# A change to a kernel

A Trainium2 kernel in raw Bass for eight cores. Each change is traced through the code before it is run; then its result is given, and at the end why.

## The inputs

The reference program's inputs, by name, type and shape, before any split over the cores:

~~~text
x: float32 [32, 56, 128]
ctx_768: float32 [32, 1500, 96]
g_xattn: float32 [1]
g_ffn: float32 [1]
L0_xattn_Wq: float32 [128, 128]
L0_xattn_bq: float32 [128]
L0_xattn_Wk: float32 [96, 128]
L0_xattn_bk: float32 [128]
L0_xattn_Wv: float32 [96, 128]
L0_xattn_bv: float32 [128]
L0_xattn_Wo: float32 [128, 128]
L0_xattn_bo: float32 [128]
L0_ffn_Wg: float32 [128, 8]
L0_ffn_bg: float32 [8]
L0_ffn_W1: float32 [8, 128, 512]
L0_ffn_b1: float32 [8, 512]
L0_ffn_W2: float32 [8, 512, 128]
L0_ffn_b2: float32 [8, 128]
~~~

## The kernel

This version passes the check below. Parts that the changes do not touch are left out, as marked.

~~~python
from contextlib import ExitStack
import numpy as np
import concourse.bass as bass
from concourse import mybir
F32 = mybir.dt.float32
F32R = mybir.dt.float32r
ALU = mybir.AluOpType
ACT = mybir.ActivationFunctionType
AX_X = mybir.AxisListType.X
NCORES = 8
P = 128
BATCHES, NQ, D = 32, 56, 128
NK, KD = 1500, 96
HEADS = 16
NE, HID = 8, 512
B = BATCHES // NCORES
TILES = 2
TP = B * NQ // TILES
TOK = B * NQ
HD = D // HEADS
QUADS = 4
QH = HEADS // QUADS
QR = QH * HD
SL = HID // P
NU = NE * SL
KEY_COLS = {"wk": D, "ident": P}
QUERY_COLS = {"wq": D, "bq": 1, "head_mask": HEADS, "quad_mask": QH, "wv": D}
LATER_COLS = {"gate_in": 2, "bo": D, "wo": D, "wg": NE, "bg": NE, "b1": NU, "b2": D, "lower": NE * NE}
def columns(table):
    at, found = 0, {}
    for name, width in table.items():
        found[name] = (at, at + width)
        at += width
    return found, at
KEY_AT, KEY_W = columns(KEY_COLS)
QUERY_AT, QUERY_W = columns(QUERY_COLS)
LATER_AT, LATER_W = columns(LATER_COLS)
def gated_xattn_moe(nc, x, ctxT_in, key_in, query_in, later_in, W1, W2, out):
    CR = KD + 1
    SCALE = float(HD) ** -0.5
    LN_EPS, GATE_EPS = 1e-5, 1e-12
    EULER = float(np.e)
    KT = 12
    KP = NK // KT
    GT = 4
    NG = KT // GT
    CK = GT * KP
    HQ = HEADS * NQ
    HALF = HQ // 2
    QN = QH * NQ
    SR = 3 * QR
    KS = SR + 1
    MT = HQ // P
    MN = MT * NG
    MH = -(-HALF // P)
    PAIRS = HEADS // 2
    PQ = 2 * NQ
    VW = 32
    VC = 2 * HD + 1
    J, R = 4, 2
    TOP = 2
    SLOTS = 5
    STEPS = 2 * KT
    GROUP = 6
    LAG = 2 * SLOTS
    SB, MB = 3, 3
    EARLY = 7
    SECOND_MAX = [(m, m + 1, g) for g in range(NG) for m in range(MH, MT)]
    MAX_JOBS = [[(m, m + 2, g) for g in range(NG) for m in range(0, MH, 2)] + SECOND_MAX]
    MAX_JOBS += [[(m, m + 1, g) for g in range(NG) for m in range(MH)] + SECOND_MAX] * (B - 1)
    FRONT = [("max", 0, 0), ("query", 1), ("max", 0, 1), ("key", 0, 2), ("max", 0, 2), ("value", 0, 0),
             ("max", 0, 3), ("select",), ("max", 0, 4), ("value", 0, 1), ("max", 0, 5), ("value", 0, 2),
             ("key", 1, 0), ("row", 0, 0), ("key", 1, 1)]
    KEYS_BY_ACT = 2
    FRONT_BANKS = {("key", 0, 0): "pv", ("key", 0, 1): "second", ("key", 0, 2): "pv", ("value", 0, 1): "pv",
                   ("key", 1, 0): "first", ("key", 1, 1): "pv"}
    WARM, WARM_COLS = 6, 208
    WORK = [
        ("m", "mv", "mm", "mvm", "", "m", "mk", "mmm", "wr", "cm", "", "mmv", "m", "cm", "mckm", "m", "wmm",
         "k", "m", "mm", "wr", "mm", "m", "k"),
        ("", "mm", "mwm", "", "mvmm", "", "", "mv", "mc", "c", "mmwrm", "mm", "", "kmc", "", "m", "wm", "m",
         "km", "mm", "", "rmw", "", "k"),
        ("m", "mm", "vmw", "mv", "m", "mm", "r", "wa", "m", "", "d", "mm", "pm", "wm", "", "v", "mm", "", "v",
         "", "wy", "rm", "", "m"),
        ("tm", "ml", "", "w", "mm", "", "m", "mw", "g", "gg", "hr", "h", "g", "w", "g", "h", "", "h", "", "h",
         "", "s", "whb", "h")]
    GW = SL * TP
    GATE_STEPS = 16
    FIRST_PAIRS = len(MAX_JOBS[0]) - len(SECOND_MAX)
    assert KT * KP == NK and MT * P == HQ and TILES * TP == TOK and TP == 2 * NQ
    with ExitStack() as stack:
        def sb(name, shape, dt=F32):
            return stack.enter_context(nc.sbuf_tensor(name, shape, dt))
        def psum(name, shape):
            return stack.enter_context(nc.psum_tensor(name, shape, F32))
        def sem(name):
            return stack.enter_context(nc.semaphore(name))
        work_ps = psum("work_ps", [P, SB + MB, 512])
        scores_ps, max_ps = work_ps[:, 0:SB], work_ps[:, SB:SB + MB]
        pv_ps = psum("pv_ps", [P, 512])
        misc_ps = psum("misc_ps", [P, 512])
        key_w = sb("key_w", [P, KEY_W])
        query_w = sb("query_w", [P, QUERY_W])
        later = sb("later", [P, LATER_W])
        def part_of(packed, table, name):
            return packed[:, table[name][0]:table[name][1]]
        wk_rows, ident = part_of(key_w, KEY_AT, "wk")[0:CR], part_of(key_w, KEY_AT, "ident")
        wq, bq_c, head_mask, quad_mask, wv = (part_of(query_w, QUERY_AT, n) for n in QUERY_COLS)
        wv_rows = wv[0:CR]
        gate_in, bo_b, wo, wg, bg_b, b1_cols, b2_rows, lower = (
# ... lines 111 to 123 left out
        q_full = sb("q_full", [P, TOK])
        q_round = sb("q_round", [P, TOK], F32R)
# ... lines 126 to 139 left out
        select = key_l[1][:].rearrange("p t k -> p (t k)")[:, 0:5 * QUADS * QR].rearrange(
            "p (g k r) -> p g k r", g=QUADS, k=5)
# ... lines 142 to 149 left out
        prob = [prob_all[0:KP, k] for k in range(SLOTS)]
        warm = prob_all[:, 0, 0:512]
        acc = sb("acc", [P, R, 2, TP])
        den_inv = sb("den_inv", [TP, HEADS])
        heads = sb("heads", [TP, D])
        headsT = sb("headsT", [P, TP])
        x_bo = sb("x_bo", [TP, TILES, D])
        x1 = sb("x1", [TP, TILES, D])
        xn2 = sb("xn2", [TP, D])
        x2T = sb("x2T", [P, TOK])
        w1 = sb("w1", [P, NE, HID])
        w2 = sb("w2", [P, NE, HID])
        gelu = [ctx_gelu[:].rearrange("p (e q) -> p e q", e=NE),
                val_gelu[:].rearrange("p (e q) -> p e q", e=NE)]
        gatesT = sb("gatesT", [P, TOK])
        x_out = sb("x_out", [TP, TILES, D])
        logit = sb("logit", [TP, NE])
        lexp = sb("lexp", [TP, NE])
        gates_all = sb("gates_all", [TP, TILES, P])
        rank = sb("rank", [TP, NE])
        lmax = sb("lmax", [TP, 1])
        lsum = sb("lsum", [TP, 1])
        cmp_gt = sb("cmp_gt", [TP, NE, NE])
        cmp_eq = sb("cmp_eq", [TP, NE, NE])
        table_warm = sb("table_warm", [P, 1])
        x_loaded = sem("x_loaded")
        key_w_loaded = sem("key_w_loaded")
        query_w_loaded = sem("query_w_loaded")
        later_loaded = sem("later_loaded")
        ctx_loaded = [sem(f"ctx_loaded{k}") for k in range(2)]
        ctx_part = [sem(f"ctx_part{g}") for g in range(NG)]
        ctx_ones_loaded = sem("ctx_ones_loaded")
        w1_loaded = sem("w1_loaded")
        w2_loaded = sem("w2_loaded")
        k_copied = [[sem(f"k{k}_half{n}_copied") for n in range(2)] for k in range(2)]
        k_part_copied = [sem(f"k_part{g}_copied") for g in range(NG)]
        out_stored = sem("out_stored")
        consts_ready = sem("consts_ready")
        first_ones_ready = sem("first_ones_ready")
        ones_copied = sem("ones_copied")
        val_ones_ready = sem("val_ones_ready")
# ... lines 191 to 200 left out
        ln_rstd = [sem(f"ln{n}_rstd") for n in (1, 2)]
        ln_done = [sem(f"ln{n}_done") for n in (1, 2)]
        xn_transposed = sem("xn_transposed")
        xnT_copied = sem("xnT_copied")
        q_projected = sem("q_projected")
        q_copied = [sem(f"q_tile{t}_copied") for t in range(TILES)]
        q_selected = sem("q_selected")
        q_mix_copied = sem("q_mix_copied")
        q_rounded = sem("q_rounded")
# ... lines 210 to 212 left out
        q_quad_ready = sem("q_quad_ready")
# ... lines 214 to 217 left out
        k_projected = sem("k_projected")
        first_h_ready = sem("first_h_ready")
# ... lines 220 to 256 left out
        def units_of(b):
            return STEPS * (b + 1)
        kinds = {
            "m": [("max", b, i) for b in range(B) for i in range(len(MAX_JOBS[b]))][FIRST_PAIRS:],
            "r": [("row", b, n) for b in range(B) for n in range(2)][1:],
            "k": [("key", b, g) for b in range(B) for g in range(NG)][NG + 2:],
            "v": [("value", b, g) for b in range(B) for g in range(NG)][NG:],
            "w": [("weigh", k) for k in range(len(units) // GROUP - 1)],
            "h": [("hidden", e) for e in range(EARLY)],
            "c": [("round", b, g) for b in range(2, B) for g in range(NG)],
            "g": [("gate", i) for i in range(3, GATE_STEPS, 3)],
            "a": [("acc",)], "d": [("heads",)], "p": [("project",)], "y": [("apply",)], "t": [("tokens",)],
            "l": [("logits",)], "s": [("gates",)], "b": [("biases",)]}
        taken = {letter: iter(jobs) for letter, jobs in kinds.items()}
        steps = {(b, step): [next(taken[letter]) for letter in WORK[b][step]]
                 for b in range(B) for step in range(STEPS)}
        def jobs_after(u):
            return steps[units[u][0], u % STEPS]
        order = [("key", 0, 0), ("key", 0, 1)] + FRONT
        for u in range(len(units)):
            order += jobs_after(u)
        max_order = [job[1:] for job in order if job[0] == "max"]
        assert all(order.count(job) == 1 for jobs in kinds.values() for job in jobs)
        late = list(range(EARLY, NE))
        def rows_of(b):
            return 2 * (b + 1)
        def read_of(job):
            if job[0] == "key":
                return k_full_ready, NG * job[1] + job[2] + 1
            if job[0] == "value":
                return val_copied, NG * job[1] + job[2] + 1
            if job[0] == "row":
                return rows_placed, 2 * job[1] + job[2] + 1
            return {"acc": (heads_ready, 1), "heads": (headsT_copied, 1), "project": (x1_ready, 1),
                    "tokens": (x2T_ready, 1), "logits": (gate_step, 1), "gates": (gates_copied, 1),
                    "biases": (biases_added, 1)}[job[0]]
        def max_size(b, i):
            return MAX_JOBS[b][i][1] - MAX_JOBS[b][i][0]
        def maxes_before(b):
            return sum(len(jobs) for jobs in MAX_JOBS[:b])
# ... lines 297 to 299 left out
        for job, k in max_at.items():
            if max_size(*job) == 2:
                max_slot[job] = SB - 1 + 2 * (k % 2)
            else:
                max_slot[job] = SB + singles % MB
                singles += 1
            used = range(max_slot[job], max_slot[job] + max_size(*job))
# ... lines 307 to 311 left out
        for job in order:
# ... lines 313 to 316 left out
        def bank_of(job):
            return {"misc": misc_ps, "pv": pv_ps, "first": scores_ps[:, 0], "second": scores_ps[:, 1]}[FRONT_BANKS.get(job, "misc")]
        def x_bank(t):
            return misc_ps[:, t * TP:(t + 1) * TP]
        def query_bank(t):
            return scores_ps[:, 0, 0:TP] if t == 0 else misc_ps[:, TOK:TOK + TP]
        def max_banks(b, i):
            return work_ps[:, max_slot[b, i]:max_slot[b, i] + max_size(b, i), 0:CK]
        def keys_copied(b, n):
            return k_copied[b % 2][n], 16 * 3 * (QUADS // 2) * (b // 2 + (n == 1 or b % 2 == 1))
        def prob_of(u):
            return prob[u // 2 % SLOTS][:, u % 2 * HALF:(u % 2 + 1) * HALF]
        def second_bank(k):
            return work_ps[0:TP, (2, 5, 3, 4)[k] if k < 4 else 5 - k % 2, 0:D]
        def hidden_bank(t, e):
            return max_ps[:, e % MB] if t == 0 else work_ps[:, e % 4]
        block = stack.enter_context(nc.Block())
        @block.sync
        def _(sp):
            def load_ctx(b):
                if b == 3:
                    sp.wait_ge(k_projected, NG * 2)
                    sp.wait_ge(val_done, NG * 2)
                sp.dma_start(ctxT[b % 2][0:KD], ctxT_in[b][0:KD].rearrange("c (t p) -> c t p", p=KP)
                             ).then_inc(ctx_loaded[b % 2], 16)
            def load_ctx_ones(k):
                sp.dma_start(ctxT[k][KD:CR], ctxT_in[k][KD:CR].rearrange("c (t p) -> c t p", p=KP)
                             ).then_inc(ctx_ones_loaded, 16)
            def copy_key_rows(b, g, tiles, copied):
                for n, part in enumerate((key_h[b % 2], key_l[b % 2], key_h[b % 2])):
                    sp.dma_start(keys[n * QR:(n + 1) * QR, b % 2, g, tiles].bitcast(F32),
                                 part[g * QR:(g + 1) * QR, tiles].bitcast(F32)).then_inc(copied, 16)
            def copy_keys(b):
                sp.wait_ge(k_l_ready, NG * (b + 1))
                for g in range(QUADS):
                    if b >= 2 and g % 2 == 0:
                        sp.wait_ge(scored, STEPS * (b - 2) + KT * (g // 2 + 1))
                    copy_key_rows(b, g, slice(0, KT), k_copied[b % 2][g // 2])
            def load_weights(src, dst, quarter, loaded):
                experts = slice(2 * quarter, 2 * quarter + 2)
                sp.dma_start(dst[:, experts], src[:, experts]).then_inc(loaded, 16)
            sp.dma_start(x_nat[:], x).then_inc(x_loaded, 16)
            for g in range(NG):
                sp.dma_start(ctxT[0][0:KD, GT * g:GT * g + GT],
                             ctxT_in[0][0:KD, g * CK:(g + 1) * CK].rearrange("c (t p) -> c t p", p=KP)
                             ).then_inc(ctx_part[g], 16)
                if g == 0:
                    for k in range(2):
                        load_ctx_ones(k)
            sp.dma_start(later[:], later_in).then_inc(later_loaded, 16)
            load_ctx(1)
            sp.wait_ge(first_ones_ready, 2)
            for k, first in ((0, 2), (1, 0), (1, 2)):
                sp.dma_start(keys[SR:KS, k, first:first + 2].bitcast(F32), keys[SR:KS, 0, 0:2].bitcast(F32)
                             ).then_inc(ones_copied, 16)
            for g in range(NG):
                sp.wait_ge(k_l_ready, g + 1)
                for quad in range(QUADS // 2):
                    copy_key_rows(0, quad, slice(GT * g, GT * g + GT), k_part_copied[g])
            for quad in range(QUADS // 2, QUADS):
                copy_key_rows(0, quad, slice(0, KT), k_copied[0][1])
            copy_keys(1)
            load_ctx(3)
            copy_keys(2)
            for n in range(4):
                load_weights(W1, w1, n, w1_loaded)
            copy_keys(3)
            for n in range(4):
                load_weights(W2, w2, n, w2_loaded)
            for t in range(TILES):
                sp.wait_ge(summed, NE * (t + 1))
                sp.dma_start(out[:, t], x_out[:, t]).then_inc(out_stored, 16)
            sp.wait_ge(out_stored, 16 * TILES)
        @block.gpsimd
        def _(pool):
            def root(n, t):
                pool.wait_ge(ln_eps[n], t + 1)
                nc.gpsimd.tensor_tensor(out=rstd[n][:, t:t + 1], in0=var_eps[n][:, t:t + 1], in1=minus_half[:, t:t + 1],
                                        op=ALU.pow).then_inc(ln_rstd[n], 1)
            def spread_heads(b, n):
                tokens = slice(b * NQ, (b + 1) * NQ)
                heads8 = slice(n * HEADS // 2, (n + 1) * HEADS // 2)
                if b >= 2:
                    pool.wait_ge(max_reduced, maxes_before(b - 1))
                nc.gpsimd.tensor_tensor(
                    out=q_h[b % 2][:, heads8, :],
                    in0=q_full[:, tokens].rearrange("p (a q) -> p a q", a=1).to_broadcast([P, HEADS // 2, NQ]),
                    in1=head_mask[:, heads8].rearrange("p (h a) -> p h a", a=1).to_broadcast([P, HEADS // 2, NQ]),
                    op=ALU.mult).then_inc(q_h_ready, 1)
            def spread_quads(b):
                tokens = slice(b * NQ, (b + 1) * NQ)
                if b >= 2:
                    pool.wait_ge(scored, units_of(b - 2))
                else:
                    pool.wait_ge(q_mix_copied, QUADS // 2)
                for g in range(QUADS):
                    last = nc.gpsimd.tensor_tensor(
                        out=q_quad[b % 2][0:3 * QR, g].rearrange("p (h q) -> p h q", q=NQ),
                        in0=q_mix[:, g:g + 1, tokens].to_broadcast([3 * QR, QH, NQ]),
                        in1=quad_mask[0:3 * QR].rearrange("p (h a) -> p h a", a=1).to_broadcast([3 * QR, QH, NQ]),
                        op=ALU.mult)
                last.then_inc(q_quad_ready, 1)
            def gate_exponentials(t):
                pool.wait_ge(gate_step, GATE_STEPS * t + 3)
                nc.gpsimd.tensor_tensor(out=lexp[:], in0=euler[:], in1=logit[:], op=ALU.pow).then_inc(gate_exp, 1)
            def value_ones(k):
                nc.gpsimd.memset(val[k][:, :, :, HD * 2:VC], 1.0).then_inc(val_ones_ready, 1)
            def split_high(b, g):
                i = NG * b + g
                pool.wait_ge(k_full_ready, i + 1)
                if b >= 2 and g == 0:
                    for n in range(b == 2, 2):
                        pool.wait_ge(*keys_copied(b - 2, n))
                    for part_copied in k_part_copied:
                        pool.wait_ge(part_copied, 16 * 3 * QUADS // 2)
                    pool.wait_ge(max_reduced, maxes_before(b - 1))
                nc.gpsimd.tensor_tensor(out=key_h[b % 2][:, GT * g:GT * g + GT].rearrange("c t p -> c (t p)"),
                                        in0=key_full[:, i % NG], in1=zero[:].to_broadcast([P, CK]), op=ALU.add
                                        ).then_inc(k_h_ready, 1)
            def split_low(b, g):
                i = NG * b + g
                tiles = slice(GT * g, GT * g + GT)
                if b < KEYS_BY_ACT:
                    pool.wait_ge(first_h_ready, i + 1)
                    pool.wait_ge(k_full_ready, i + 1)
                else:
                    pool.wait_ge(k_h_ready, i - NG * KEYS_BY_ACT + 1)
                nc.gpsimd.tensor_tensor(out=key_l[b % 2][:, tiles].rearrange("c t p -> c (t p)"),
                                        in0=key_full[:, i % NG],
                                        in1=key_h[b % 2][:, tiles].rearrange("c t p -> c (t p)").bitcast(F32),
                                        op=ALU.subtract).then_inc(k_l_ready, 1)
            def ctx_low(b, g):
                i = NG * (b - 2) + g
                pool.wait_ge(ctx_h_ready, i + 1)
                if i >= 2:
                    pool.wait_ge(k_projected, 2 * NG + i - 1)
                nc.gpsimd.tensor_tensor(out=ctx_l[:, i % 2],
                                        in0=ctxT[b % 2][:, GT * g:GT * g + GT].rearrange("c t p -> c (t p)"),
                                        in1=ctx_h[:, i % 2].bitcast(F32), op=ALU.subtract).then_inc(ctx_l_ready, 1)
            nc.gpsimd.memset(warm, 0.0).then_inc(warm_ready, 1)
            nc.gpsimd.memset(minus_half[:], -0.5).then_inc(consts_ready, 1)
            nc.gpsimd.memset(euler[:], EULER).then_inc(consts_ready, 1)
            nc.gpsimd.memset(zero[:], 0.0).then_inc(consts_ready, 1)
            nc.gpsimd.memset(gates_all[:], 0.0).then_inc(consts_ready, 1)
            nc.gpsimd.memset(select.bitcast(F32), 0.0).then_inc(select_zeros_ready, 1)
            nc.gpsimd.memset(neg_max[:].bitcast(F32), 0.0).then_inc(neg_zeros_ready, 1)
            pool.wait_ge(consts_ready, 4)
            for t in range(TILES):
                root(0, t)
            pool.wait_ge(query_w_loaded, 16)
            value_ones(0)
            value_ones(1)
            pool.wait_ge(q_copied[0], 1)
            spread_heads(0, 1)
            split_low(0, 0)
            split_low(0, 1)
            pool.wait_ge(q_rounded, 1)
            nc.gpsimd.tensor_tensor(out=q_low[:], in0=q_full[:], in1=q_round[:].bitcast(F32), op=ALU.subtract
                                    ).then_inc(q_split, 1)
            split_low(0, 2)
            spread_quads(0)
            spread_heads(1, 0)
            for g in range(NG):
                split_low(1, g)
            nc.gpsimd.tensor_tensor(out=wk_h[:], in0=wk_rows, in1=zero[0:CR].to_broadcast([CR, D]), op=ALU.add
                                    ).then_inc(wk_h_ready, 1)
            pool.wait_ge(wk_h_ready, 1)
            nc.gpsimd.tensor_tensor(out=wk_l[:], in0=wk_rows, in1=wk_h[:].bitcast(F32), op=ALU.subtract
                                    ).then_inc(wk_l_ready, 1)
            spread_heads(1, 1)
            ctx_low(2, 0)
            spread_quads(1)
            ctx_low(2, 1)
            for n in range(2):
                spread_heads(2, n)
            split_high(2, 0)
            split_low(2, 0)
            ctx_low(2, 2)
            for g in range(1, NG):
                split_high(2, g)
                split_low(2, g)
            spread_quads(2)
            ctx_low(3, 0)
            ctx_low(3, 1)
            for n in range(2):
                spread_heads(3, n)
            split_high(3, 0)
            split_low(3, 0)
            ctx_low(3, 2)
            for g in range(1, NG):
                split_high(3, g)
                split_low(3, g)
            pool.wait_ge(bo_ready, 1)
            nc.gpsimd.tensor_tensor(out=x_bo[:], in0=x_nat[:],
                                    in1=bo_gated[:].rearrange("p (a d) -> p a d", a=1).to_broadcast([TP, TILES, D]),
                                    op=ALU.add).then_inc(x_bo_ready, 1)
            spread_quads(3)
            for t in range(TILES):
                root(1, t)
                gate_exponentials(t)
        @block.scalar
        def _(act):
            act.dma_start(key_w[:], key_in).then_inc(key_w_loaded, 16)
            act.dma_start(query_w[:], query_in).then_inc(query_w_loaded, 16)
            def key_job(b, g):
                i = NG * b + g
                bank = bank_of(("key", b, g))
                act.wait_ge(k_projected, i + 1)
                if b < KEYS_BY_ACT:
                    nc.scalar.activation(key_h[b][:, GT * g:GT * g + GT],
                                         bank[:, 0:CK].rearrange("c (t p) -> c t p", p=KP),
                                         ACT.Copy).then_inc(first_h_ready, 1)
                    if i == 0:
                        copy_xnT(1)
                if b >= 1:
                    act.wait_ge(k_l_ready, i - NG + 1)
                nc.scalar.activation(key_full[:, i % NG], bank[:, 0:CK], ACT.Copy).then_inc(k_full_ready, 1)
            def copy_xnT(t):
                act.wait_ge(xn_transposed, t + 1)
                nc.scalar.activation(xnT[:, t * TP:(t + 1) * TP], x_bank(t), ACT.Copy
                                     ).then_inc(xnT_copied, 1)
            def row_job(b, n):
                first, end = ((0, MH), (MH, MT))[n]
                act.wait_ge(max_transposed, 2 * b + n + 1)
                if b >= 2:
                    act.wait_ge(scored, units_of(b - 2))
                nc.scalar.activation(q_quad[b % 2][SR:KS].rearrange("p g n -> p (g n)")[:, first * P:end * P],
                                     misc_ps[0:KS - SR, 0:(end - first) * P], ACT.Copy).then_inc(rows_placed, 1)
            def round_ctx(b, g):
                i = NG * (b - 2) + g
                act.wait_ge(ctx_loaded[b % 2], 16 * ((b + 1) // 2))
                if i >= 2:
                    act.wait_ge(k_projected, 2 * NG + i - 1)
                nc.scalar.activation(ctx_h[:, i % 2], ctxT[b % 2][:, GT * g:GT * g + GT].rearrange("c t p -> c (t p)"),
                                     ACT.Copy).then_inc(ctx_h_ready, 1)
            def value_job(b, g):
                act.wait_ge(val_done, NG * b + g + 1)
                nc.scalar.activation(val[b % 2][:, GT * g:GT * g + GT, :, 0:2 * HD],
                                     bank_of(("value", b, g))[0:KP].rearrange("k (t p d) -> k t p d", t=GT, d=2 * HD),
                                     ACT.Copy).then_inc(val_copied, 1)
            def finish_acc(b):
                act.wait_ge(pv_done, units_of(b))
                if b == 2:
                    act.wait_ge(acc_transposed, 1)
                half = slice((b % 2) * NQ, (b % 2 + 1) * NQ)
                nc.scalar.activation(acc[:].rearrange("p r a q -> p (r a) q")[:, :, half],
                                     pv_ps[:, 0:R * PQ].rearrange("p (n q) -> p n q", q=NQ),
                                     ACT.Copy).then_inc(acc_copied, 1)
            def do(job):
                if job[0] == "key":
                    key_job(*job[1:])
                elif job[0] == "value":
                    value_job(*job[1:])
                elif job[0] == "row" and job[1] >= 1:
                    row_job(*job[1:])
                elif job[0] == "round":
                    round_ctx(*job[1:])
                elif job[0] == "weigh" and GROUP * (job[1] + 1) % STEPS == 0:
                    finish_acc(GROUP * (job[1] + 1) // STEPS - 1)
            act.wait_ge(key_w_loaded, 16)
            act.wait_ge(select_zeros_ready, 1)
            ident_quads = ident.rearrange("p (g a r) -> p g a r", g=QUADS, a=1)
            nc.scalar.activation(select[:, :, 0:2], ident_quads.to_broadcast([P, QUADS, 2, QR]), ACT.Copy)
            nc.scalar.activation(select[:, :, 4:5], ident_quads, ACT.Copy).then_inc(select_ready, 1)
            nc.scalar.activation(ident_r[:], ident, ACT.Copy).then_inc(ident_ready, 1)
            copy_xnT(0)
            key_job(0, 0)
            key_job(0, 1)
            act.wait_ge(q_projected, 2)
            nc.scalar.activation(q_full[:, TP:TOK], query_bank(1), ACT.Identity, bias=bq_c
                                 ).then_inc(q_copied[1], 1)
            for t in range(TILES):
                act.wait_ge(q_copied[t], 1)
            nc.scalar.activation(q_round[:], q_full[:], ACT.Copy).then_inc(q_rounded, 1)
            for job in FRONT:
                if job == ("select",):
                    act.wait_ge(q_selected, 1)
                    for a in range(QUADS // 2):
                        nc.scalar.activation(q_mix[:, 2 * a:2 * a + 2],
                                             scores_ps[0:SR, a, 0:2 * TOK].rearrange("p (g q) -> p g q", g=2),
                                             ACT.Copy).then_inc(q_mix_copied, 1)
                do(job)
                if job == ("value", 0, NG - 1):
                    act.wait_ge(k_projected, NG)
                    act.dma_start(ctxT[0][0:KD], ctxT_in[2][0:KD].rearrange("c (t p) -> c t p", p=KP)
                                  ).then_inc(ctx_loaded[0], 16)
            for u, (b, t, n) in enumerate(units):
                step = u % STEPS
                act.wait_ge(scored, u + 1)
                if u >= LAG:
                    act.wait_ge(pv_done, u - LAG + 1)
                nc.scalar.activation(prob_of(u), scores_ps[0:KP, u % SB, 0:HALF], ACT.Exp, scale=SCALE
                                     ).then_inc(exp_done, 1)
                if u == 1:
                    act.wait_ge(later_loaded, 16)
                    nc.scalar.activation(gate_tanh[:], gate_in, ACT.Tanh).then_inc(tanh_ready, 1)
                for job in jobs_after(u):
                    do(job)
            nc.scalar.activation(table_warm[:], gate_tanh[:, 0:1], ACT.Gelu)
            def gelu_pair(n):
                act.wait_ge(hidden_kept, 2 * n + 2)
                nc.scalar.activation(gelu[0][:, 2 * n:2 * n + 2], gelu[0][:, 2 * n:2 * n + 2], ACT.Gelu
                                     ).then_inc(gelu_done, 1)
            def gelu_second(e):
                if e % 2:
                    act.wait_ge(hidden_kept, NE + e // 2 + 1)
                    nc.scalar.activation(gelu[1][:, e], gelu[1][:, e], ACT.Gelu).then_inc(gelu_done, 1)
                else:
                    act.wait_ge(hidden_done, NE + e + 1)
                    for sl in range(SL):
                        units = slice(sl * TP, (sl + 1) * TP)
# ... lines 628 to 635 left out
        def _(dve):
# ... lines 637 to 643 left out
            def norm_apply(n, t, dst, src):
                dve.wait_ge(ln_rstd[n], t + 1)
                nc.vector.tensor_scalar(dst, src, mean_var[n][:, t, 0:1], rstd[n][:, t:t + 1],
                                        ALU.subtract, ALU.mult).then_inc(ln_done[n], 1)
            def max_job(b, i):
                m0, m1, g = MAX_JOBS[b][i]
# ... lines 650 to 665 left out
            def place_row(n):
                first, end = ((0, MH), (MH, MT))[n]
                dve.wait_ge(max_transposed, n + 1)
                nc.vector.tensor_copy(q_quad[0][SR:KS].rearrange("p g n -> p (g n)")[:, first * P:end * P],
                                      misc_ps[0:KS - SR, 0:(end - first) * P]).then_inc(rows_placed, 1)
            def finish_acc():
                dve.wait_ge(pv_done, len(units))
                half = slice((B - 1) % 2 * NQ, ((B - 1) % 2 + 1) * NQ)
                nc.vector.tensor_copy(acc[:].rearrange("p r a q -> p (r a) q")[:, :, half],
                                      pv_ps[:, 0:R * PQ].rearrange("p (n q) -> p n q", q=NQ)).then_inc(acc_copied, 1)
            def denominators(t):
                dve.wait_ge(acc_transposed, t + 1)
                nc.vector.reciprocal(den_inv[:].rearrange("q (n a) -> q n a", a=1),
                                     misc_ps[0:TP, :].rearrange("q (n w) -> q n w", w=VW)[:, :, 2 * HD:2 * HD + 1]
                                     ).then_inc(den_ready, 1)
# ... lines 681 to 690 left out
            def copy_headsT(t):
                dve.wait_ge(heads_transposed, t + 1)
                nc.vector.tensor_copy(headsT[:], misc_ps[:, 0:TP]).then_inc(headsT_copied, 1)
# ... lines 694 to 700 left out
            def copy_tokens(t):
                dve.wait_ge(x2_transposed, t + 1)
                nc.vector.tensor_copy(x2T[:, t * TP:(t + 1) * TP], misc_ps[:, 0:TP]).then_inc(x2T_ready, 1)
# ... lines 704 to 750 left out
            def copy_gates(t):
                dve.wait_ge(gates_transposed, t + 1)
                nc.vector.tensor_copy(gatesT[:, t * TP:(t + 1) * TP], misc_ps[:, 0:TP]).then_inc(gates_copied, 1)
            def add_biases(t):
                dve.wait_ge(biases_done, t + 1)
                nc.vector.tensor_tensor(x_out[:, t], misc_ps[0:TP, 0:D], x1[:, t], ALU.add).then_inc(biases_added, 1)
# ... lines 757 to 773 left out
            def scale_bias():
                dve.wait_ge(tanh_ready, 1)
                nc.vector.tensor_scalar(bo_gated[:], bo_b[0:TP], gate_tanh[0:TP, 0:1], None, ALU.mult
                                        ).then_inc(bo_ready, 1)
            def do(job):
                if job[0] == "max":
                    max_job(*job[1:])
                elif job[0] == "row" and job[1] == 0:
                    place_row(job[2])
                elif job[0] == "hidden":
                    keep_hidden(0, job[1])
                elif job[0] == "acc":
                    denominators(0)
                    normalise(0)
                elif job[0] == "heads":
                    copy_headsT(0)
                elif job[0] == "project":
                    residual(0)
                elif job[0] == "apply":
                    norm_apply(1, 0, xn2[:], x1[:, 0])
                elif job[0] == "tokens":
                    copy_tokens(0)
                elif job[0] == "logits":
                    for i in range(3):
                        gate(0, i)
                elif job[0] == "gate":
                    for i in range(job[1], min(GATE_STEPS, job[1] + 3)):
                        gate(0, i)
                elif job[0] == "gates":
                    copy_gates(0)
                elif job[0] == "biases":
                    add_biases(0)
# ... lines 806 to 810 left out
            for t in range(TILES):
                norm_apply(0, t, xn[:, t], x_nat[:, t])
            dve.wait_ge(q_projected, 1)
            nc.vector.tensor_scalar(q_full[:, 0:TP], query_bank(0), bq_c, None, ALU.add
                                    ).then_inc(q_copied[0], 1)
            dve.wait_ge(q_copied[0], 1)
            heads8 = slice(0, HEADS // 2)
            nc.vector.tensor_tensor(
# ... lines 819 to 861 left out
        def _(pe):
            mm = nc.tensor.matmul
            def claim(job):
                if bank_wait[job] is not None:
                    pe.wait_ge(*bank_wait[job])
                return bank_of(job)
            def key_job(b, g):
                bank = claim(("key", b, g))
                if b == 0:
                    pe.wait_ge(ctx_part[g], 16)
                    if g == 0:
                        pe.wait_ge(ctx_ones_loaded, 32)
                elif b == 1 and g == 0:
                    pe.wait_ge(ctx_loaded[1], 16)
                if b < 2:
                    mm(bank[:, 0:CK], wk_rows, ctxT[b % 2][:, GT * g:GT * g + GT], start=True, stop=True
                       ).then_inc(k_projected, 1)
                else:
                    i = NG * (b - 2) + g
                    pe.wait_ge(wk_l_ready, 1)
                    pe.wait_ge(ctx_h_ready, i + 1)
                    mm(bank[:, 0:CK], wk_h[:], ctx_h[:, i % 2], start=True, stop=False)
                    mm(bank[:, 0:CK], wk_l[:], ctx_h[:, i % 2], start=False, stop=False)
                    pe.wait_ge(ctx_l_ready, i + 1)
                    mm(bank[:, 0:CK], wk_h[:], ctx_l[:, i % 2], start=False, stop=True).then_inc(k_projected, 1)
            def max_job(b, i):
                m0, m1, g = MAX_JOBS[b][i]
# ... lines 889 to 903 left out
                for m in range(m0, m1):
                    last = mm(banks[:, m - m0], q_h[b % 2][:].rearrange("p h q -> p (h q)")[:, m * P:(m + 1) * P],
                              key_h[b % 2][:, GT * g:GT * g + GT], start=True, stop=True)
                last.then_inc(max_scored, 1)
            def row_job(b, n):
                bank = claim(("row", b, n))
                pe.wait_ge(neg_max_ready, 2 * b + n + 1)
                if b == n == 0:
                    pe.wait_ge(ident_ready, 1)
                first, end = ((0, MH), (MH, MT))[n]
                for m in range(first, end):
                    last = mm(bank[:, (m - first) * P:(m - first + 1) * P], neg_max[:, m], ident_r[:],
                              start=True, stop=True)
                last.then_inc(max_transposed, 1)
            def value_job(b, g):
                bank = claim(("value", b, g))
                if (b, g) == (0, 0):
                    pe.wait_ge(query_w_loaded, 16)
                if b >= 2 and g == 0:
                    pe.wait_ge(ctx_loaded[b % 2], 16 * ((b + 1) // 2))
                for t in range(GT):
                    last = mm(bank[0:KP, t * D:(t + 1) * D], ctxT[b % 2][:, GT * g + t], wv_rows,
                              start=True, stop=True)
                last.then_inc(val_done, 1)
            def select_quads():
                pe.wait_ge(select_ready, 1)
                pe.wait_ge(q_split, 1)
                pe.wait_ge(*read_of(("key", 0, 1)))
                for g in range(QUADS):
                    place = scores_ps[0:SR, g // 2, (g % 2) * TOK:(g % 2 + 1) * TOK]
                    mm(place, select[:, g, 0:3].rearrange("p k r -> p (k r)"), q_round[:],
                       start=True, stop=False)
                    last = mm(place, select[:, g, 2:5].rearrange("p k r -> p (k r)"), q_low[:],
                              start=False, stop=True)
                last.then_inc(q_selected, 1)
            def score_unit(u):
                b, t, n = units[u]
                if b == 0 and n == 0 and t % GT == 0:
                    pe.wait_ge(k_part_copied[t // GT], 16 * 3 * QUADS // 2)
                if t == 0:
                    if b or n:
                        pe.wait_ge(*keys_copied(b, n))
                    if n == 0:
                        pe.wait_ge(q_quad_ready, b + 1)
                    if u == 0:
                        pe.wait_ge(first_ones_ready, 2)
                        pe.wait_ge(*read_of(("key", 1, 0)))
                    else:
                        pe.wait_ge(ones_copied, 16 * 3)
                    pe.wait_ge(rows_placed, 2 * b + n + 1)
                if u >= SB:
                    pe.wait_ge(exp_done, u - SB + 1)
                for g in (2 * n, 2 * n + 1):
                    last = mm(scores_ps[0:KP, u % SB, (g % 2) * QN:(g % 2 + 1) * QN], keys[0:KS, b % 2, g, t],
                              q_quad[b % 2][0:KS, g], start=True, stop=True)
                last.then_inc(scored, 1)
            def value_unit(u):
                b, t, r = units[u]
                pe.wait_ge(exp_done, u + 1)
                if t == 0 and r == 0:
                    pe.wait_ge(val_copied, NG * (b + 1))
                    if b == 0:
                        pe.wait_ge(*read_of(("key", 1, 1)))
                    pe.wait_ge(val_ones_ready, min(b + 1, 2))
                    if b >= 1:
                        pe.wait_ge(acc_copied, b)
                for j in range(J):
                    last = mm(pv_ps[VW * j:VW * j + VC, r * PQ:(r + 1) * PQ], val[b % 2][:, t, J * r + j, :],
                              prob_of(u)[:, j * PQ:(j + 1) * PQ], start=(t == 0 and r == 0), stop=(t == KT - 1),
                              skip_group_check=True)
                last.then_inc(pv_done, 1)
            def transpose_acc(t):
                pe.wait_ge(acc_copied, 2 * t + 2)
# ... lines 977 to 980 left out
                for n in range(2 * R):
                    last = nc.tensor.transpose(misc_ps[0:TP, n * P:(n + 1) * P], acc[:, n // 2, n % 2], ident)
                last.then_inc(acc_transposed, 1)
            def transpose_heads(t):
                pe.wait_ge(heads_ready, t + 1)
                if t == 0:
                    claim(("heads",))
                nc.tensor.transpose(misc_ps[:, 0:TP], heads[:], ident[0:TP, 0:TP]).then_inc(heads_transposed, 1)
            def project(t):
                pe.wait_ge(headsT_copied, t + 1)
                if t == 0:
                    claim(("project",))
                mm(misc_ps[0:TP, 0:D], headsT[:], wo, start=True, stop=True).then_inc(projected, 1)
            def transpose_tokens(t):
                pe.wait_ge(ln_done[1], t + 1)
                if t == 0:
                    claim(("tokens",))
                nc.tensor.transpose(misc_ps[:, 0:TP], xn2[:], ident[0:TP, 0:TP]).then_inc(x2_transposed, 1)
            def make_logits(t):
                pe.wait_ge(x2T_ready, t + 1)
                if t == 0:
                    claim(("logits",))
                mm(misc_ps[0:TP, 0:NE], x2T[:, t * TP:(t + 1) * TP], wg, start=True, stop=True).then_inc(logits_done, 1)
            def transpose_gates(t):
                pe.wait_ge(gate_step, GATE_STEPS * (t + 1))
                if t == 0:
                    claim(("gates",))
                nc.tensor.transpose(misc_ps[:, 0:TP], gates_all[:, t], ident[0:TP, 0:TP]
                                    ).then_inc(gates_transposed, 1)
            def weigh_biases(t):
                pe.wait_ge(gates_copied, t + 1)
                if t == 0:
                    claim(("biases",))
                mm(misc_ps[0:TP, 0:D], gatesT[:, t * TP:(t + 1) * TP], b2_rows, start=True, stop=True
                   ).then_inc(biases_done, 1)
            def hidden(t, e):
                if t == 0:
                    if e == 0:
                        pe.wait_ge(w1_loaded, 16 * 4)
                    if e < MB:
                        pe.wait_ge(max_reduced, maxes_before(B))
                    else:
                        pe.wait_ge(hidden_kept, e - MB + 1)
                else:
                    if e >= 4 and e % 2:
# ... lines 1026 to 1031 left out
                for sl in range(SL):
                    last = mm(bank[:, sl * TP:(sl + 1) * TP], w1[:, e, sl * P:(sl + 1) * P],
                              x2T[:, t * TP:(t + 1) * TP], start=True, stop=True)
                last.then_inc(hidden_done, 1)
            def second(k):
                t, e = k // NE, k % NE
                pe.wait_ge(gelu_done, e // 2 + 1 if t == 0 else NE // 2 + e + 1)
                if k == 0:
                    pe.wait_ge(w2_loaded, 16 * 4)
                if 1 <= k < 4:
                    pe.wait_ge(hidden_kept, NE - 3 + k)
                elif k >= 4:
                    pe.wait_ge(summed, 2 if k == 4 else k - 1)
                for sl in range(SL):
                    last = mm(second_bank(k), gelu[t][:, e, sl * TP:(sl + 1) * TP],
                              w2[:, e, sl * D:(sl + 1) * D], start=(sl == 0), stop=(sl == SL - 1))
                last.then_inc(multiplied, 1)
            def keep_warm():
                mm(pv_ps[:, 0:WARM_COLS], warm[:, 0:P], warm[:, 0:WARM_COLS], start=True, stop=True)
            def transpose_x(t):
                pe.wait_ge(ln_done[0], t + 1)
                if t:
                    pe.wait_ge(xnT_copied, t)
                nc.tensor.transpose(x_bank(t), xn[:, t], ident[0:TP, 0:TP]).then_inc(xn_transposed, 1)
            def project_queries(t):
                pe.wait_ge(xnT_copied, t + 1)
                if t == 0:
                    pe.wait_ge(query_w_loaded, 16)
                mm(query_bank(t), wq, xnT[:, t * TP:(t + 1) * TP], start=True, stop=True
                   ).then_inc(q_projected, 1)
            pe.wait_ge(warm_ready, 1)
            for i in range(WARM):
                keep_warm()
            pe.wait_ge(key_w_loaded, 16)
            transpose_x(0)
            keep_warm()
            project_queries(0)
            key_job(0, 0)
            transpose_x(1)
            key_job(0, 1)
            def do(job):
                if job[0] == "key":
                    key_job(*job[1:])
                elif job[0] == "value":
                    value_job(*job[1:])
                elif job[0] == "max":
                    max_job(*job[1:])
                elif job[0] == "row":
                    row_job(*job[1:])
                elif job[0] == "weigh":
                    for v in range(GROUP * job[1], GROUP * (job[1] + 1)):
                        value_unit(v)
                elif job[0] == "hidden":
                    hidden(0, job[1])
                elif job[0] == "query":
                    project_queries(1)
                elif job[0] == "select":
                    select_quads()
                elif job[0] == "acc":
                    transpose_acc(0)
                elif job[0] == "heads":
                    transpose_heads(0)
                elif job[0] == "project":
                    project(0)
                elif job[0] == "tokens":
                    transpose_tokens(0)
                elif job[0] == "logits":
                    make_logits(0)
                elif job[0] == "gates":
                    transpose_gates(0)
                elif job[0] == "biases":
                    weigh_biases(0)
# ... lines 1104 to 1135 left out
def _packed(table, width, parts):
    a = np.zeros((P, width), np.float32)
    for name, v in parts.items():
        a[0:v.shape[0], table[name][0]:table[name][1]] = v
    return a
def kernel(x, ctx_768, g_xattn, g_ffn, L0_xattn_Wq, L0_xattn_bq, L0_xattn_Wk, L0_xattn_bk, L0_xattn_Wv, L0_xattn_bv,
# ... lines 1142 to 1144 left out
    def rows(v):
        return np.broadcast_to(np.asarray(v).reshape(1, -1), (P, np.asarray(v).size))
# ... lines 1147 to 1151 left out
    query_in = _packed(QUERY_AT, QUERY_W, {
        "head_mask": (part[:, None] // HD == np.arange(HEADS)[None]).astype(np.float32),
        "quad_mask": (part[:, None] // HD % QH == np.arange(QH)[None]).astype(np.float32),
        "wq": Wq, "bq": bq[:, None],
        "wv": np.concatenate([np.asarray(L0_xattn_Wv), np.asarray(L0_xattn_bv)[None]], axis=0)})
# ... lines 1157 to 1169 left out
    args = [nc.dram_tensor(f"{n}_dram", a.shape, F32, kind="ExternalInput").ap() for n, a in in_maps[0].items()]
    out = nc.dram_tensor("out_dram", (TP, TILES, D), F32, kind="ExternalOutput").ap()
# ... lines 1172 to 1177 left out
~~~

## The check

Each version is built for the chip and then run in the instruction-level simulator with its race detector on. The run must end, and the outputs must be finite and agree with the reference within bounds. A version can fail by a data race, a semaphore race, a deadlock, NaN or inf, wrong values, a read of memory that it has not written, or a refusal by the build. The simulator fills memory that was never written with NaN and refuses most reads of bytes that still belong to an earlier tile.

## Change 1, to the kernel above

~~~diff
--- before.py
+++ after.py
@@ -68,13 +68,13 @@
     SECOND_MAX = [(m, m + 1, g) for g in range(NG) for m in range(MH, MT)]
     MAX_JOBS = [[(m, m + 2, g) for g in range(NG) for m in range(0, MH, 2)] + SECOND_MAX]
     MAX_JOBS += [[(m, m + 1, g) for g in range(NG) for m in range(MH)] + SECOND_MAX] * (B - 1)
-    FRONT = [("max", 0, 0), ("query", 1), ("max", 0, 1), ("key", 0, 2), ("max", 0, 2), ("value", 0, 0),
-             ("max", 0, 3), ("select",), ("max", 0, 4), ("value", 0, 1), ("max", 0, 5), ("value", 0, 2),
+    FRONT = [("value", 0, 0), ("max", 0, 0), ("key", 0, 1), ("max", 0, 1), ("query", 1), ("max", 0, 2), ("key", 0, 2),
+             ("max", 0, 3), ("value", 0, 1), ("max", 0, 4), ("select",), ("max", 0, 5), ("value", 0, 2),
              ("key", 1, 0), ("row", 0, 0), ("key", 1, 1)]
     KEYS_BY_ACT = 2
-    FRONT_BANKS = {("key", 0, 0): "pv", ("key", 0, 1): "second", ("key", 0, 2): "pv", ("value", 0, 1): "pv",
-                   ("key", 1, 0): "first", ("key", 1, 1): "pv"}
-    WARM, WARM_COLS = 6, 208
+    FRONT_BANKS = {("key", 0, 0): "pv", ("value", 0, 0): "second", ("key", 0, 1): "pv", ("key", 0, 2): "second",
+                   ("value", 0, 1): "pv", ("key", 1, 0): "first", ("key", 1, 1): "pv"}
+    WARM, WARM_COLS = 6, 192
     WORK = [
         ("m", "mv", "mm", "mvm", "", "m", "mk", "mmm", "wr", "cm", "", "mmv", "m", "cm", "mckm", "m", "wmm",
          "k", "m", "mm", "wr", "mm", "m", "k"),
@@ -175,6 +175,7 @@
         x_loaded = sem("x_loaded")
         key_w_loaded = sem("key_w_loaded")
         query_w_loaded = sem("query_w_loaded")
+        wv_loaded = sem("wv_loaded")
         later_loaded = sem("later_loaded")
         ctx_loaded = [sem(f"ctx_loaded{k}") for k in range(2)]
         ctx_part = [sem(f"ctx_part{g}") for g in range(NG)]
@@ -272,7 +273,7 @@
                  for b in range(B) for step in range(STEPS)}
         def jobs_after(u):
             return steps[units[u][0], u % STEPS]
-        order = [("key", 0, 0), ("key", 0, 1)] + FRONT
+        order = [("key", 0, 0)] + FRONT
         for u in range(len(units)):
             order += jobs_after(u)
         max_order = [job[1:] for job in order if job[0] == "max"]
@@ -410,12 +411,13 @@
                 else:
                     pool.wait_ge(q_mix_copied, QUADS // 2)
                 for g in range(QUADS):
-                    last = nc.gpsimd.tensor_tensor(
+                    half = nc.gpsimd.tensor_tensor(
                         out=q_quad[b % 2][0:3 * QR, g].rearrange("p (h q) -> p h q", q=NQ),
                         in0=q_mix[:, g:g + 1, tokens].to_broadcast([3 * QR, QH, NQ]),
                         in1=quad_mask[0:3 * QR].rearrange("p (h a) -> p h a", a=1).to_broadcast([3 * QR, QH, NQ]),
                         op=ALU.mult)
-                last.then_inc(q_quad_ready, 1)
+                    if g % 2:
+                        half.then_inc(q_quad_ready, 1)
             def gate_exponentials(t):
                 pool.wait_ge(gate_step, GATE_STEPS * t + 3)
                 nc.gpsimd.tensor_tensor(out=lexp[:], in0=euler[:], in1=logit[:], op=ALU.pow).then_inc(gate_exp, 1)
@@ -461,11 +463,10 @@
             nc.gpsimd.memset(select.bitcast(F32), 0.0).then_inc(select_zeros_ready, 1)
             nc.gpsimd.memset(neg_max[:].bitcast(F32), 0.0).then_inc(neg_zeros_ready, 1)
             pool.wait_ge(consts_ready, 4)
-            for t in range(TILES):
-                root(0, t)
+            root(0, 0)
+            pool.wait_ge(ln_done[0], 1)
+            root(0, 1)
             pool.wait_ge(query_w_loaded, 16)
-            value_ones(0)
-            value_ones(1)
             pool.wait_ge(q_copied[0], 1)
             spread_heads(0, 1)
             split_low(0, 0)
@@ -474,16 +475,19 @@
             nc.gpsimd.tensor_tensor(out=q_low[:], in0=q_full[:], in1=q_round[:].bitcast(F32), op=ALU.subtract
                                     ).then_inc(q_split, 1)
             split_low(0, 2)
+            value_ones(0)
+            value_ones(1)
             spread_quads(0)
             spread_heads(1, 0)
-            for g in range(NG):
+            for g in range(2):
                 split_low(1, g)
+            spread_heads(1, 1)
+            split_low(1, 2)
             nc.gpsimd.tensor_tensor(out=wk_h[:], in0=wk_rows, in1=zero[0:CR].to_broadcast([CR, D]), op=ALU.add
                                     ).then_inc(wk_h_ready, 1)
             pool.wait_ge(wk_h_ready, 1)
             nc.gpsimd.tensor_tensor(out=wk_l[:], in0=wk_rows, in1=wk_h[:].bitcast(F32), op=ALU.subtract
                                     ).then_inc(wk_l_ready, 1)
-            spread_heads(1, 1)
             ctx_low(2, 0)
             spread_quads(1)
             ctx_low(2, 1)
@@ -517,7 +521,9 @@
         @block.scalar
         def _(act):
             act.dma_start(key_w[:], key_in).then_inc(key_w_loaded, 16)
-            act.dma_start(query_w[:], query_in).then_inc(query_w_loaded, 16)
+            first, end = QUERY_AT["wv"]
+            act.dma_start(query_w[:, 0:first], query_in[:, 0:first]).then_inc(query_w_loaded, 16)
+            act.dma_start(query_w[:, first:end], query_in[:, first:end]).then_inc(wv_loaded, 16)
             def key_job(b, g):
                 i = NG * b + g
                 bank = bank_of(("key", b, g))
@@ -581,14 +587,14 @@
             nc.scalar.activation(ident_r[:], ident, ACT.Copy).then_inc(ident_ready, 1)
             copy_xnT(0)
             key_job(0, 0)
-            key_job(0, 1)
-            act.wait_ge(q_projected, 2)
-            nc.scalar.activation(q_full[:, TP:TOK], query_bank(1), ACT.Identity, bias=bq_c
-                                 ).then_inc(q_copied[1], 1)
-            for t in range(TILES):
-                act.wait_ge(q_copied[t], 1)
-            nc.scalar.activation(q_round[:], q_full[:], ACT.Copy).then_inc(q_rounded, 1)
             for job in FRONT:
+                if job == ("query", 1):
+                    act.wait_ge(q_projected, 2)
+                    nc.scalar.activation(q_full[:, TP:TOK], query_bank(1), ACT.Identity, bias=bq_c
+                                         ).then_inc(q_copied[1], 1)
+                    for t in range(TILES):
+                        act.wait_ge(q_copied[t], 1)
+                    nc.scalar.activation(q_round[:], q_full[:], ACT.Copy).then_inc(q_rounded, 1)
                 if job == ("select",):
                     act.wait_ge(q_selected, 1)
                     for a in range(QUADS // 2):
@@ -918,7 +924,7 @@
             def value_job(b, g):
                 bank = claim(("value", b, g))
                 if (b, g) == (0, 0):
-                    pe.wait_ge(query_w_loaded, 16)
+                    pe.wait_ge(wv_loaded, 16)
                 if b >= 2 and g == 0:
                     pe.wait_ge(ctx_loaded[b % 2], 16 * ((b + 1) // 2))
                 for t in range(GT):
@@ -928,7 +934,7 @@
             def select_quads():
                 pe.wait_ge(select_ready, 1)
                 pe.wait_ge(q_split, 1)
-                pe.wait_ge(*read_of(("key", 0, 1)))
+                pe.wait_ge(*read_of(("key", 0, 2)))
                 for g in range(QUADS):
                     place = scores_ps[0:SR, g // 2, (g % 2) * TOK:(g % 2 + 1) * TOK]
                     mm(place, select[:, g, 0:3].rearrange("p k r -> p (k r)"), q_round[:],
@@ -943,8 +949,7 @@
                 if t == 0:
                     if b or n:
                         pe.wait_ge(*keys_copied(b, n))
-                    if n == 0:
-                        pe.wait_ge(q_quad_ready, b + 1)
+                    pe.wait_ge(q_quad_ready, 2 * b + n + 1)
                     if u == 0:
                         pe.wait_ge(first_ones_ready, 2)
                         pe.wait_ge(*read_of(("key", 1, 0)))
@@ -1047,7 +1052,7 @@
                               w2[:, e, sl * D:(sl + 1) * D], start=(sl == 0), stop=(sl == SL - 1))
                 last.then_inc(multiplied, 1)
             def keep_warm():
-                mm(pv_ps[:, 0:WARM_COLS], warm[:, 0:P], warm[:, 0:WARM_COLS], start=True, stop=True)
+                mm(max_ps[:, MB - 1, 0:WARM_COLS], warm[:, 0:P], warm[:, 0:WARM_COLS], start=True, stop=True)
             def transpose_x(t):
                 pe.wait_ge(ln_done[0], t + 1)
                 if t:
@@ -1063,12 +1068,11 @@
             for i in range(WARM):
                 keep_warm()
             pe.wait_ge(key_w_loaded, 16)
+            key_job(0, 0)
             transpose_x(0)
             keep_warm()
             project_queries(0)
-            key_job(0, 0)
             transpose_x(1)
-            key_job(0, 1)
             def do(job):
                 if job[0] == "key":
                     key_job(*job[1:])
~~~

### Trace

1. Hunks in diff order.
 - FRONT is reordered: ("value",0,0) leads, ("key",0,1) moves into FRONT, and "query" and "select" move.
 - FRONT_BANKS: value(0,0) goes to "second", key(0,1) to "pv", key(0,2) to "second". WARM_COLS becomes 192.
 - New semaphore wv_loaded. `order` begins with one key job.
 - spread_quads increments q_quad_ready after g=1 and g=3.
 - Pool: a ln_done[0] wait stands between the two roots; value_ones and spread_heads(1,1) move.
 - ACT: query_w is loaded in two DMAs; key(0,1) and the query copy and round move into the FRONT loop.
 - PE: value(0,0) waits on wv_loaded; select waits on key(0,2); score_unit waits `2 * b + n + 1`; warm matmuls go to max_ps bank 2; key(0,0) precedes transpose_x(0).

2. Do both halves of the query load cover their readers? The widths are wq 128, bq 1, head_mask 16, quad_mask 4, wv 128, so wv spans 149:277 and QUERY_W is 277. No column is missed. PE reads wq after `pe.wait_ge(query_w_loaded, 16)`. The Pool reads the masks after the same wait. DVE and ACT read bq_c after q_projected, which follows that wait. wv_rows is read only in value_job; the first is value(0,0) after `pe.wait_ge(wv_loaded, 16)`. Each DMA has its own semaphore and a full 16.

3. Start of PE. The six warm matmuls write work_ps bank 5. key(0,0) writes pv after key_w_loaded, ctx_part[0] at 16 and ctx_ones_loaded at 32; SP issues these without waiting on PE. transpose_x(0) then writes misc, and ACT waits for xn_transposed 1. keep_warm writes bank 5 again. Can an engine be reading bank 5? The first reader of that bank is DVE for max(0,1), the pair with k=1 in slot 4 (banks 4, 5), after its matmuls. PE matmuls complete in program order, so the warm writes come first. `warm` lies in prob_all and is overwritten only by Exp, which waits on scored, after these matmuls.

4. Layer norm handshake. Pool runs root(0,0), then waits ln_done[0] at 1. DVE's norm_apply(0,0) needs only ln_rstd 1, then increments ln_done. root(0,1) waits ln_eps 2, whose increment is in norm_stats (left out). The printed loop has only the two applies, so statistics lie before it. norm_apply(0,1) needs ln_rstd 2, which follows. No cycle is visible.

5. Does ACT stall PE? ACT: copy_xnT(0), key(0,0) with k_projected 1, copy_xnT(1) needing xn_transposed 2, then key_full. PE reaches transpose_x(1) with only ln_done 2 and xnT_copied 1 and does not need key(0,1). ACT next does value(0,0) (val_done 1), then key(0,1). PE issues value(0,0), max(0,0), key(0,1), max(0,1), query(1). max(0,0) needs q_h and key_h of group 0: DVE's q_h comes from q_projected 1 and key_h is already written. ACT meets the query branch after key(0,1), where q_projected 2 is reachable. Pool's split_low(0,1) needs k_full_ready 2, then q_rounded; both come from that same ACT prefix. PE's select needs q_split and k_full_ready 3, with key(0,2) earlier in both queues. This chain has no cycle.

6. Data of the moved jobs. value(0,0) reads ctxT[0] tiles 0..3, covered by ctx_part[0] waited in key(0,0). value(0,1) reads tiles 4..7 after key(0,1); value(0,2) reads tiles 8..11 after key(0,2). Max pairs: MH=4, so jobs 0,1 use g=0, jobs 2,3 use g=1, and jobs 4,5 use g=2. key(0,1) precedes job 2 and key(0,2) precedes job 4. The exact waits of max_job are left out.

7. Bank walk.
 - pv: key(0,0), key(0,1), value(0,1), key(1,1). The reads are k_full_ready 1, k_full_ready 2, val_copied 2, then the first value_unit waits on key(1,1).
 - second: value(0,0), key(0,2), select. key(0,2) should claim val_copied 1; the loop that fills bank_wait is left out. Select writes bank 1 after `pe.wait_ge(*read_of(("key", 0, 2)))`.
 - Would bank 0 still be read by DVE? q_split follows q_rounded, for which ACT waits q_copied[0].
 - misc: project_queries(1) waits xnT_copied 2. The next writer is now value(0,2), after select on PE; q_split implies q_copied[1], so ACT has finished reading query_bank(1).
 - first: key(1,0) keeps its place after select; its claim value is not printed.

8. Early scores. With q_quad_ready at 1 only quads 0 and 1 need to be written. Units run 12 per n (copy_keys waits `KT * (g // 2 + 1)`), so u=0 has n=0 and reads g=0,1 after 1. u=12 waits 2 and reads g=2,3. For b=1 the waits are 3 and 4, and for b=3 they are 7 and 8; eight increments exist. Could g=1's increment come before g=0 has landed? The Trainium skill's GPSIMD page says each Q7 core runs its share in order and that completion needs all eight cores, so g=0 is covered. Pool writes of g=2,3 are to other columns than PE reads. Bank 1 for u=1 also needs the q_mix copies finished: spread_quads(0) waits q_mix_copied 2 before any increment. Reuse of q_quad for b=2 still waits scored 24.

9. Pool moves. value_ones fills only column 2*HD, and value_unit waits val_ones_ready; the ACT value copies write 0:2*HD, so the late memset touches other bytes. `select` aliases key_l[1]: split_low(1,0) needs k_full_ready 4, and ACT does key(1,0) only after q_selected. spread_heads(1,1) reads tokens 56..111 of tile 0, ready since q_copied[0], and keeps its rank among the q_h_ready increments. wk_h has no reader before its own wait.

10. ctxT[0] reload: ACT issues it after value(0,2) with k_projected 3 and val_done 3, both counts still meaning all of batch 0. Values and keys keep their order in g, so the count-based waits hold.

11. Weighing. No printed line yields a certain or possible fault. The riskiest new access is select_quads overwriting bank 1, which now holds key(0,2); the changed wait on `read_of(("key", 0, 2))` closes it. The claim of value(0,0) and key(0,2) rests partly on unseen lines. The forecast is that the version passes.

Verdict before the run: it passes the check (chance of passing: 88 in 100).

### Result

The version passed the check.

## Why change 1 passed

A near version failed with a data race:

~~~text
PsumBankConflict: PSUM bank conflict (core 0): Activation READ(pv_ps) and the earlier PE WRITE(pv_ps) both use PSUM bank 6, partitions 0-31, and nothing orders them: the earlier instruction is PE instruction #9 and engine Activation is only synchronized with PE instructions through #8.
Prior Instruction I-1147 :  PE Matmult out=[dt.float32@pv_ps_set:[[512, 128], [1, 192]]] in=[dt.float32@prob_all_set:[[4480, 128], [1, 192]], dt.float32@prob_all_set:[[4480, 128], [1, 128]]] start_tensor_calc=True stop_tensor_calc=True tile_size=(128, 128) tile_position=(0, 0) 
[cut]
~~~

From that version to this one:

~~~diff
--- before.py
+++ after.py
@@ -1053,5 +1053,5 @@
                 last.then_inc(multiplied, 1)
             def keep_warm():
-                mm(pv_ps[:, 0:WARM_COLS], warm[:, 0:P], warm[:, 0:WARM_COLS], start=True, stop=True)
+                mm(max_ps[:, MB - 1, 0:WARM_COLS], warm[:, 0:P], warm[:, 0:WARM_COLS], start=True, stop=True)
             def transpose_x(t):
                 pe.wait_ge(ln_done[0], t + 1)
~~~

The riskiest place is the lone `keep_warm()` between `transpose_x(0)` and `project_queries(0)`. The change moves `key_job(0, 0)` ahead of it, and that job's result sits in `"pv"` until the scalar engine has read it. In the near version `keep_warm` wrote `pv_ps[:, 0:WARM_COLS]`. Counting PE matmuls gives six warm ones, the key as #7, the transpose as #8 and the lone warm one as #9. ACT runs `copy_xnT(0)`, which waits for the transpose, then reads the key bank. It is therefore synchronized through #8 and nothing orders it against #9, exactly as the message says for bank 6.

In the original kernel all warm matmuls preceded `key_job(0, 0)` on PE, so the key's own count covered them. Now `mm(max_ps[:, MB - 1, 0:WARM_COLS]` writes `work_ps` bank 5. Its first reader on another engine follows later PE matmuls into that bank, most likely `("max", 0, 1)` in banks 4 and 5. The rule comes from the message and the Trainium skill's PSUM page: two engines must not touch one bank and quadrant unordered. The same page has matmuls complete in program order.

The trace in hindsight. The forecast was right. Step 3 decided it: it places the moved warm matmul between the transpose and the query projection and finds no reader of bank 5 before later PE matmuls. It does not say that pv would have clashed there.

Step 5 is false in "PE reaches transpose_x(1) with only ln_done 2 and xnT_copied 1". Before it PE also waits `key_w_loaded`, `ctx_part[0]`, `ctx_ones_loaded` and, in `project_queries(0)`, `query_w_loaded`. It also waits `warm_ready`, a Pool memset. The others are loads, and none of the five depends on PE, so its no-cycle finding stands.

Step 3 is false where "SP issues these" takes in `key_w_loaded`: ACT issues that load, with `act.dma_start(key_w[:], key_in)` as its first instruction. That too waits on nothing from PE, so the step's conclusion holds.

Steps 4, 6, 7 and 11 rest partly on left-out lines: `norm_stats`, `max_job` waits and the `bank_wait` loop. The pass settles those doubts for the simulator only. A run on a chip is not run.

To carry over. When a job is moved ahead of filler matmuls, check whether the filler's PSUM bank now holds that job's unread result, and which PE instruction the reader's waits actually reach.
